# A change to a kernel

A Trainium2 kernel in raw Bass. Each change is traced through the code before it is run; then its result is given, and at the end why.

## The inputs

From the reference program:

~~~python
kernel_name = 'mk_flamingo_gated_d1_seqx_r8_e5e71d'
~~~

The reference program's inputs, by name, type and shape:

~~~text
x: float32 [32, 128, 128]
ctx_2048: float32 [32, 128, 256]
mask_BxS2_fk1: float32 [32, 128]
g_xattn: float32 [1]
g_ffn: float32 [1]
L0_xattn_W_src: float32 [256, 256]
L0_xattn_b_src: float32 [256]
L0_xattn_W_tgt: float32 [128, 128]
L0_xattn_b_tgt: float32 [128]
L0_xattn_W_out: float32 [128, 256]
L0_xattn_b_out: float32 [128]
L0_ffn_router_w: float32 [8, 128]
L0_ffn_w1: float32 [8, 128, 512]
L0_ffn_w2: float32 [8, 512, 128]
~~~

## The kernel

This version passes the check below. Parts that the changes do not touch are left out, as marked.

~~~python
from contextlib import ExitStack
import concourse.bass as bass
from concourse import mybir
F32 = mybir.dt.float32
BF16 = mybir.dt.bfloat16
U32 = mybir.dt.uint32
I32 = mybir.dt.int32
F32R = mybir.dt.float32r
ALU = mybir.AluOpType
ACT = mybir.ActivationFunctionType
AX = mybir.AxisListType
BATCH = 32
T = 128
D = 128
SRC = 256
FCH = SRC // 128
HEADS = 8
HD = D // HEADS
HALF = HEADS // 2
VPAD = 32
EXPERTS = 8
HID = 512
HCH = HID // 128
GROUP = 4
GROUPS = BATCH // GROUP
EPS = 1e-5
SCALE = float(HD) ** -0.5
MASKED = 1e30
LAG_PROJ = 4
LAG_SCORE = 5
LAG_ST = 6
LAG_PV = 7
LAG_O = 8
LAG_OUT = 3
LAG_ROUTE = 4
LAG_SEND = 5
DRAINED = GROUPS + LAG_SEND
ROW = D + 2
CAP = BATCH * T
REGION = CAP + 128
PICKS = 2 * BATCH * T
RING = 8
XRING = 4
LAG_UP = 1
LAG_DOWN = 2
SLOTS = PICKS // 128 + EXPERTS - 1
SPARE = SLOTS - PICKS // 128
NOWHERE = 1 << 20
SENDS = (range(0), range(0, 3), range(3, 6), range(6, 8))
KQ = 4
def each_step(eng, body):
    for g in range(DRAINED):
        for k in range(GROUP):
            body(g, k)
def sequence(g, k, lag):
    n = GROUP * g + (k - lag)
    if isinstance(n, int) and not 0 <= n < BATCH:
        return None
    return n
def group(g, lag):
    n = g - lag
    if isinstance(n, int) and not 0 <= n < GROUPS:
        return None
    return n
def outbox(G):
    shared = GROUPS - LAG_ROUTE
    if not isinstance(G, int) or G <= shared:
        return 0, G
    i = (G - shared) % 2
    return i, (G - shared - i) // 2 + (shared if i == 0 else 0)
def each_slot(eng, body):
    for r in range(RING):
        body(0, r)
    with eng.Fori(1, SLOTS // RING) as q:
        for r in range(RING):
            body(q, r)
    for n in range(SLOTS // RING * RING, SLOTS + LAG_DOWN):
        body(n // RING, n % RING)
def slot_of(q, r, lag):
    j = RING * q + (r - lag)
    if isinstance(j, int) and not 0 <= j < SLOTS:
        return None
    return j
def wait(eng, sem, value):
    if not isinstance(value, int) or value > 0:
        eng.wait_ge(sem, value)
def gated_cross_attention_moe(nc, x, ctxT, mask, weights, vectors, w1, w2, ident_c, tables_c,
                              integers_c, rows, picked, out):
    with ExitStack() as stack:
        def sb(name, shape, dt=F32):
            return stack.enter_context(nc.sbuf_tensor(name, shape, dt))
        def bank(name, cols=512):
            return stack.enter_context(nc.psum_tensor(name, [128, cols], F32))
        def sem(name):
            return stack.enter_context(nc.semaphore(name))
        ident = sb("ident", [128, 128])
        tables = sb("tables", [128, HEADS + SLOTS + EXPERTS + 128 + EXPERTS * EXPERTS])
# ... lines 98 to 103 left out
        dest = integers[:, 0:PICKS // 128].rearrange("p (b k) -> p b k", k=2)
        padmeta = integers[:, PICKS // 128:]
        strict_b = sb("strict_b", [128, 128], BF16)
        ones_b = sb("ones_b", [128, 128], BF16)
        padrow = sb("padrow", [128, ROW])
        regions = sb("regions", [128, EXPERTS])
        wts = sb("wts", [128, FCH * SRC + D + 2 * D + 128 + 3])
        wsrc = wts[:, 0:FCH * SRC].rearrange("p (c o) -> p c o", c=FCH)
        wtgt = wts[:, FCH * SRC:FCH * SRC + D]
        wout = wts[:, FCH * SRC + D:FCH * SRC + 3 * D]
        router = wts[:, FCH * SRC + 3 * D:FCH * SRC + 3 * D + 128]
        bkey = wts[:, FCH * SRC + 3 * D + 128:FCH * SRC + 3 * D + 129]
        bqry = wts[:, FCH * SRC + 3 * D + 129:FCH * SRC + 3 * D + 130]
        bval = wts[:, FCH * SRC + 3 * D + 130:]
        vecs = sb("vecs", [128, D + 2])
        bout = vecs[:, 0:D]
        gates = vecs[:, D:]
        wout_g = sb("wout_g", [128, 2, D])
        bout_g = sb("bout_g", [128, D])
        tgates = sb("tgates", [128, 2])
        w1s = sb("w1s", [128, EXPERTS, HID])
        w2s = sb("w2s", [128, EXPERTS, HCH, D])
        maskbc = sb("maskbc", [128, BATCH * T])
        maskn = sb("maskn", [BATCH, T])
        pen = sb("pen", [128, BATCH * T], BF16)
        pencol = sb("pencol", [128, BATCH])
        headcol = sb("headcol", [128, HALF])
        negident = sb("negident", [128, 128], F32R)
        scratch = sb("scratch", [128, 32])
        pscratch = sb("pscratch", [128, 32])
        ascratch = sb("ascratch", [128, 2])
        minus_half = sb("minus_half", [128, GROUP])
        xs = sb("xs", [128, BATCH, D])
        ctxs = sb("ctxs", [128, GROUP, FCH, T])
        xn = sb("xn", [128, GROUP, D])
        xnT = sb("xnT", [128, 2, T])
        kT = sb("kT", [128, KQ, T])
        qT = sb("qT", [128, KQ, T])
        kblk = sb("kblk", [128, KQ, HALF, T])
        qblk = sb("qblk", [128, KQ, HALF, T])
        vals = sb("vals", [128, 4, HEADS, VPAD])
        probT = sb("probT", [128, 2, HEADS, T])
        rowmax = sb("rowmax", [128, KQ, HEADS], F32R)
        oT = sb("oT", [128, 2, T])
        rsum = sb("rsum", [128, 2, HEADS])
        on = sb("on", [128, GROUP, D])
        onT = sb("onT", [128, GROUP, T])
        st1 = sb("st1", [128, GROUP, 6])
        mv1 = sb("mv1", [128, GROUP, 2])
        ve1 = sb("ve1", [128, GROUP])
        nm1 = sb("nm1", [128, GROUP])
        rs1 = sb("rs1", [128, GROUP])
        mr1 = sb("mr1", [128, GROUP])
        st2 = sb("st2", [128, GROUP, 6])
        mv2 = sb("mv2", [128, GROUP, 2])
# ... lines 159 to 177 left out
        before = sb("before", [128, EXPERTS], BF16)
# ... lines 179 to 203 left out
        yb = [half.rearrange("p (g b k d) -> p g b k d", b=GROUP, k=2, d=D)[:, g]
              for half in (w1s[:, :, :].rearrange("p e h -> p (e h)"), maskbc[:, :])
              for g in range(GROUPS // 2)]
        ps_ts = bank("ps_ts", 2 * 512)
        ps_st = bank("ps_st", 2 * 512)
        ps_score = [ps_ts[:, 0:512], ps_ts[:, 512:1024]]
        ps_xT = bank("ps_xT")
        ps_proj = bank("ps_proj")
        ps_o = bank("ps_o")
        ps_tail = bank("ps_tail")
        ps_y = [ps_proj, ps_o]
        ps_x = [ps_xT, ps_tail]
        s_ident = sem("s_ident")
# ... lines 217 to 219 left out
        s_mask0 = sem("s_mask0")
        s_mask = sem("s_mask")
        s_w1 = sem("s_w1")
        s_ffnw = sem("s_ffnw")
        s_x = sem("s_x")
        s_ctx = [sem(f"s_ctx{i}") for i in range(GROUP)]
        s_zero = sem("s_zero")
        s_pool0 = sem("s_pool0")
        s_gate = sem("s_gate")
        s_setup = sem("s_setup")
        s_ones = sem("s_ones")
        s_bias = sem("s_bias")
        s_pad0 = sem("s_pad0")
        s_pen = sem("s_pen")
        s_maskT = sem("s_maskT")
        s_pencol = sem("s_pencol")
        s_late = sem("s_late")
        s_st1 = sem("s_st1")
        s_nm1 = sem("s_nm1")
        s_ln1 = sem("s_ln1")
        s_rs1 = sem("s_rs1")
        s_mr1 = sem("s_mr1")
        s_xn = sem("s_xn")
        s_xb = sem("s_xb")
        s_xT = sem("s_xT")
        s_xnT = sem("s_xnT")
        s_proj = sem("s_proj")
        s_k = sem("s_k")
        s_q = sem("s_q")
        s_v = sem("s_v")
        s_xo = sem("s_xo")
        s_kblk = sem("s_kblk")
        s_qblk = sem("s_qblk")
        s_sc = sem("s_sc")
        s_max = sem("s_max")
        s_st = sem("s_st")
        s_exp = sem("s_exp")
        s_pv = sem("s_pv")
        s_oT = sem("s_oT")
        s_o = sem("s_o")
        s_rsum = sem("s_rsum")
        s_on = sem("s_on")
        s_onTp = sem("s_onTp")
        s_onT = sem("s_onT")
        s_oproj = sem("s_oproj")
        s_x2 = sem("s_x2")
        s_st2 = sem("s_st2")
        s_nm2 = sem("s_nm2")
        s_ln2 = sem("s_ln2")
        s_rs2 = sem("s_rs2")
        s_x2n = sem("s_x2n")
        s_x2Tp = sem("s_x2Tp")
        s_x2nT = sem("s_x2nT")
        s_xr = sem("s_xr")
        s_lg = sem("s_lg")
# ... lines 275 to 291 left out
        f_settled = sem("f_settled")
        s_yb = [sem(f"s_yb{i}") for i in range(GROUPS)]
        s_y1 = sem("s_y1")
        s_y2 = sem("s_y2")
        s_out = sem("s_out")
        ROUTE = 23
        SELECTED = 18
        STATS = 2 * GROUP
        POS = 5
        SEND = 16 * 2 * GROUP
        PLAN = 16
        PAD_ROWS = 3
        x_v = x.rearrange("b t d -> t b d")
        out_v = out.rearrange("b t d -> t b d")
        picked_v = picked.rearrange("(b t k) d -> t b k d", t=T, k=2)
        mask_v = mask.rearrange("b t -> (b t)").unsqueeze(0)
        M0 = 2 * GROUP * T
        ROWS = (slice(0, 64), slice(64, 128))
        def flat(ap):
            return ap.rearrange("p a b -> p (a b)")
        def heads(ap):
            return ap.rearrange("p (h s) -> p h s", h=HALF)
        def seqs(ap):
            return ap.rearrange("p (b s) -> p b s", b=GROUP)
        def experts_of(engine, first, count):
            at = (slot_exp[0:1, first:first + count] if isinstance(first, int)
                  else slot_exp[0:1, bass.ds(first, count)])
            _, values = nc.values_load_multi_w_load_instructions(
                at, engines=[engine], min_val=0, max_val=EXPERTS - 1,
                skip_runtime_bounds_check_because="the plan takes the minimum with the last expert")
            return [bass.ds(v, 1) for v in values]
        block = stack.enter_context(nc.Block())
        @block.sync
        def _(sp):
            def row_of(at, highest):
                return nc.values_load(
                    at, engines=[mybir.EngineType.SP], min_val=0, max_val=highest,
                    skip_runtime_bounds_check_because="no expert has more than CAP rows, and no "
                    "slot past an expert's last one starts behind SPARE slots of zeros")
            sp.dma_start(xs[:, 0:GROUP, :], x_v[:, 0:GROUP, :]).then_inc(s_x, 16)
            sp.dma_start(ident[:, :], ident_c).then_inc(s_ident, 16)
            sp.dma_start(wts[:, :], weights).then_inc(s_wts, 16)
            sp.dma_start(vecs[:, :], vectors.broadcast_to([128, D + 2])).then_inc(s_wts, 16)
            for b in range(2):
                sp.dma_start(ctxs[:, b, :, :], ctxT[:, b, :, :]).then_inc(s_ctx[b], 16)
            sp.dma_start(maskbc[:, 0:M0], mask_v[:, 0:M0].broadcast_to([128, M0])).then_inc(s_mask0, 16)
            sp.dma_start(tables[:, :], tables_c).then_inc(s_tables, 16)
            sp.dma_start(maskn[:, :], mask).then_inc(s_tables, 16)
# ... lines 340 to 344 left out
            def loads(g, more=True, experts=False):
                if more:
# ... lines 347 to 350 left out
                    sp.dma_start(maskbc[:, bass.ds(GROUP * T * (g + 1), GROUP * T)],
                                 mask_v[:, bass.ds(GROUP * T * (g + 1), GROUP * T)]
                                 .broadcast_to([128, GROUP * T])).then_inc(s_mask, 16)
                for b in range(GROUP):
                    sp.wait_ge(s_proj, GROUP * g + (b - GROUP + 1))
# ... lines 356 to 364 left out
            loads(2, experts=True)
            with sp.Fori(3, GROUPS - 1) as g:
                loads(g)
            loads(GROUPS - 1, more=False)
            for e in range(EXPERTS):
                sp.dma_start(w2s[:, e, :, :], w2[e, :, :].rearrange("(c p) d -> p c d", p=128)
                             ).then_inc(s_ffnw, 16)
            sp.wait_ge(s_pad0, 2)
            sp.dma_start(rows[EXPERTS * REGION:EXPERTS * REGION + 128 * SPARE, :]
                         .rearrange("(i p) c -> p i c", p=128),
                         padrow[:, :].unsqueeze(1).broadcast_to([128, SPARE, ROW])).then_inc(s_pads, 16)
            sp.wait_ge(s_plan, PAD_ROWS)
            for e in range(EXPERTS):
# ... lines 378 to 381 left out
            sp.wait_ge(s_pads, 16 * (1 + EXPERTS))
            for i, used in (outbox(GROUPS - 2), outbox(GROUPS - 1)):
                sp.wait_ge(s_send[i], SEND * (used + 1))
            for r in range(RING):
                sp.dma_start(xg[:, r, :], rows[bass.ds(first[r], 128), :]).then_inc(f_load[r], 16)
            def load(j, r):
                at = row_of(slot_row[0:1, j:j + 1] if isinstance(j, int)
                            else slot_row[0:1, bass.ds(j, 1)], (EXPERTS + 1) * REGION - 128)
                sp.wait_ge(f_send[r], 2 * (j - r))
                sp.dma_start(xg[:, r, :], rows[bass.ds(at, 128), :]).then_inc(f_load[r], 16)
# ... lines 392 to 396 left out
            for r in range(RING):
                sp.wait_ge(f_send[r], 16 * len(range(r, SLOTS, RING)))
            for G in range(GROUPS):
                sp.dma_start(yb[G], picked_v[:, GROUP * G:GROUP * (G + 1), :, :]).then_inc(s_yb[G], 16)
            sp.wait_ge(s_out, 16 * GROUPS)
        @block.gpsimd
        def _(pool):
            nc.gpsimd.memset(minus_half[:, :], -0.5).then_inc(s_zero, 1)
            nc.gpsimd.memset(vals[:, :, :, :], 0.0).then_inc(s_zero, 1)
            pool.wait_ge(s_zero, 2)
            nc.gpsimd.memset(vals[:, :, :, HD:HD + 1], 1.0).then_inc(s_pool0, 1)
            def step(g, k):
                G = group(g, 0)
                if k == 1 and G is not None:
                    pool.wait_ge(s_ln1, G + 1)
                    wait(pool, s_xn, GROUP * G)
                    nc.gpsimd.tensor_tensor(rs1[:, :], ve1[:, :], minus_half[:, :],
                                            ALU.pow).then_inc(s_rs1, 1)
                    pool.wait_ge(s_rs1, G + 1)
                    pool.wait_ge(s_nm1, G + 1)
                    nc.gpsimd.tensor_tensor(mr1[:, :], nm1[:, :], rs1[:, :], ALU.mult).then_inc(s_mr1, 1)
                G = group(g, LAG_OUT)
                if k == 2 and G is not None:
                    pool.wait_ge(s_ln2, G + 1)
                    wait(pool, s_x2n, GROUP * G)
                    nc.gpsimd.tensor_tensor(rs2[:, :], ve2[:, :], minus_half[:, :],
                                            ALU.pow).then_inc(s_rs2, 1)
                n = sequence(g, k, LAG_PROJ)
                if n is not None:
                    r = (k - LAG_PROJ) % KQ
                    if isinstance(n, int) and n == 0:
                        pool.wait_ge(s_late, 2)
                    pool.wait_ge(s_k, n + 1)
                    wait(pool, s_sc, n - 3)
                    nc.gpsimd.tensor_tensor(
                        kblk[:, r, :, :], kT[:, r, :].unsqueeze(1).broadcast_to([128, HALF, T]),
                        headcol[:, :].unsqueeze(2).broadcast_to([128, HALF, T]), ALU.mult).then_inc(s_kblk, 1)
                    pool.wait_ge(s_q, n + 1)
                    wait(pool, s_st, n - 3)
                    nc.gpsimd.tensor_tensor(
                        qblk[:, r, :, :], qT[:, r, :].unsqueeze(1).broadcast_to([128, HALF, T]),
                        headcol[:, :].unsqueeze(2).broadcast_to([128, HALF, T]), ALU.mult).then_inc(s_qblk, 1)
                G = group(g, 1)
                if k == 0 and G is not None:
                    if isinstance(G, int) and G == 0:
                        pool.wait_ge(s_mask0, 16)
                    wait(pool, s_mask, 16 * (G - 1))
                    cols = bass.ds(GROUP * T * G, GROUP * T)
                    nc.gpsimd.tensor_scalar(pen[:, cols], maskbc[:, cols], -1.0, MASKED,
                                            ALU.add, ALU.mult).then_inc(s_pen, 1)
                G = group(g, LAG_SEND)
                if SENDS[k] and G is not None:
                    i = outbox(G)[0]
                    pool.wait_ge(s_pos, POS * G + POS)
                    pool.wait_ge(s_rt, ROUTE * G + ROUTE)
                    pool.wait_ge(s_xr, 2 * G + 2)
                    settled()
                    for t in SENDS[k]:
                        pick, b = divmod(t, GROUP)
                        nc.gpsimd.indirect_dma_start(
                            out=rows, out_offset=bass.IndirectOffsetOnAxis(
                                ap=posi[:, i, pick, b:b + 1], axis=0),
                            in_=xr[:, i, pick, b, :], in_offset=None).then_inc(s_send[i], 16)
                G = group(g, 0)
                if k == 3 and G is not None:
                    if isinstance(g, int) and g == 0:
                        pool.wait_ge(s_setup, 3)
                        pool.wait_ge(s_tables, 32)
                    pool.wait_ge(s_xn, GROUP * G + GROUP)
                    nc.gpsimd.tensor_tensor(
                        xs[:, bass.ds(GROUP * G, GROUP), :], xs[:, bass.ds(GROUP * G, GROUP), :],
                        bout_g[:, :].unsqueeze(1).broadcast_to([128, GROUP, D]),
                        ALU.add).then_inc(s_xb, 1)
            bound = pool.to_reg(PICKS - 1)
            carriers = []
            def settled():
                carriers.append(None)
                c = len(carriers) % 32
                return nc.gpsimd.tensor_tensor(pscratch[0:1, c:c + 1], minus_half[0:1, 0:1],
                                               minus_half[0:1, 0:1], ALU.add)
            each_step(pool, step)
            def send(j, r):
                pool.wait_ge(f_y, j + 1)
                wait(pool, f_settled, j)
                settled().then_inc(f_settled, 1)
                nc.gpsimd.indirect_dma_start(
                    out=picked, out_offset=bass.IndirectOffsetOnAxis(
                        ap=xg[:, r, D + 1:D + 2].bitcast(I32), axis=0),
                    in_=yo[:, r, :], in_offset=None, bounds_check=bound,
                    oob_is_err=False).then_inc(f_send[r], 16)
            for r in range(RING):
                send(r, r)
            with pool.Fori(1, SLOTS // RING) as q:
                for r in range(RING):
                    send(RING * q + r, r)
# ... lines 492 to 494 left out
        def _(act):
            act.wait_ge(s_wts, 32)
            nc.scalar.activation(tgates[:, :], gates, ACT.Tanh).then_inc(s_gate, 1)
            def normalise(G, seqs_of):
                for b in seqs_of:
                    nc.scalar.activation(
                        xn[:, b, :], xs[:, bass.ds(GROUP * G + b, 1), :].rearrange("p o d -> p (o d)"),
                        ACT.Identity, bias=mr1[:, b:b + 1], scale=rs1[:, b:b + 1]).then_inc(s_xn, 1)
            def step(g, k):
                n = sequence(g, k, LAG_PROJ)
                if n is not None:
                    act.wait_ge(s_xT, n + 1)
                    wait(act, s_proj, n - 1)
                    nc.scalar.activation(xnT[:, (k - LAG_PROJ) % 2, :], ps_xT[:, 0:T],
                                         ACT.Copy).then_inc(s_xnT, 1)
                n = sequence(g, k, LAG_ST)
                if n is not None:
                    r = (k - LAG_ST) % 2
                    if isinstance(n, int) and n == 0:
                        act.wait_ge(s_pencol, 1)
                    act.wait_ge(s_st, n + 1)
                    wait(act, s_pv, n - 1)
                    nc.scalar.activation(
                        probT[:, r, :, :].rearrange("p (i a) t -> p i (a t)", a=2),
                        ps_st[:, :].rearrange("p (i c) -> p i c", c=2 * T), ACT.Exp, scale=SCALE,
                        bias=pencol[:, bass.ds(n, 1)]).then_inc(s_exp, 1)
                G = group(g, LAG_OUT)
                if k == 0 and G is not None:
                    act.wait_ge(s_onTp, G + 1)
                    wait(act, s_oproj, G)
                    nc.scalar.activation(flat(onT[:, :, :]), ps_tail[:, :], ACT.Copy).then_inc(s_onT, 1)
                n = sequence(g, k, LAG_PROJ)
                if n is not None:
                    act.wait_ge(s_proj, n + 1)
                    wait(act, s_st, n - 3)
                    nc.scalar.activation(kT[:, (k - LAG_PROJ) % KQ, :], ps_proj[:, 0:T], ACT.Identity,
                                         bias=bkey).then_inc(s_k, 1)
                    wait(act, s_pv, n - 3)
                    nc.scalar.activation(
                        vals[:, (k - LAG_PROJ) % 4, :, 0:HD],
                        ps_proj[:, 2 * T:3 * T].rearrange("p (h c) -> p h c", c=HD),
                        ACT.Copy).then_inc(s_v, 1)
                G = group(g, LAG_ROUTE)
                if k == 0 and G is not None:
                    act.wait_ge(s_x2Tp, G + 1)
                    wait(act, s_lg, G)
                    nc.scalar.activation(flat(x2nT[:, :, :]), ps_tail[:, :],
                                         ACT.Copy).then_inc(s_x2nT, 1)
                n = sequence(g, k, LAG_PV)
                if n is not None:
                    act.wait_ge(s_pv, n + 1)
                    wait(act, s_o, n)
                    nc.scalar.activation(flat(oT[:, :, :]), ps_o[:, 0:2 * T], ACT.Copy).then_inc(s_oT, 1)
                G = group(g, LAG_ROUTE)
                if k == 2 and G is not None:
                    act.wait_ge(s_rt, ROUTE * G + 2)
                    nc.scalar.activation(flat(lexp[:, :, :]), flat(lcen[:, :, :]),
                                         ACT.Exp).then_inc(s_lexp, 1)
                G = group(g, LAG_ROUTE)
                if k == 3 and G is not None:
                    box, used = outbox(G)
                    wait(act, s_send[box], SEND * used)
                    for i in range(2):
                        nc.scalar.activation(xr[:, box, i, :, 0:D], x2n[:, :, :],
                                             ACT.Copy).then_inc(s_xr, 1)
                G = group(g, 0)
                if k == 2 and G is not None:
                    act.wait_ge(s_mr1, G + 1)
                    wait(act, s_xT, GROUP * (G - 1) + 3)
                    normalise(G, range(3))
                if k == 3 and G is not None:
                    wait(act, s_xT, GROUP * G)
                    normalise(G, range(3, GROUP))
            each_step(act, step)
            nc.scalar.activation(ascratch[:, :], tgates[:, :], ACT.Gelu)
            def work(q, r):
                j = slot_of(q, r, 0)
                if j is not None:
                    act.wait_ge(f_xT, j + 1)
                    wait(act, f_up, j - XRING + 1)
                    nc.scalar.activation(xt[:, r % XRING, :], ps_x[r % 2][:, 0:128],
                                         ACT.Copy).then_inc(f_xt, 1)
                j = slot_of(q, r, LAG_UP)
                if j is not None:
                    i = (r - LAG_UP) % 2
                    act.wait_ge(f_up, j + 1)
                    wait(act, f_down, j - 1)
                    nc.scalar.activation(hid[:, i, :, :], heads(ps_score[i][:, :]),
                                         ACT.Gelu).then_inc(f_gelu, 1)
            each_slot(act, work)
            for G in range(GROUPS):
                act.wait_ge(s_y2, G + 1)
                act.dma_start(out_v[:, GROUP * G:GROUP * (G + 1), :],
                              xs[:, GROUP * G:GROUP * (G + 1), :]).then_inc(s_out, 16)
        @block.vector
        def _(dve):
            carriers = []
            def settled():
                carriers.append(None)
                c = len(carriers) % 32
                nc.vector.memset(scratch[:, c:c + 1], 0.0)
            def statistics(G, s, st, mv, ve, nm, done, used):
                wait(dve, used, GROUP * G)
                settled()
                for b in range(GROUP):
                    nc.vector.bn_stats(st[:, b, :], xs[:, bass.ds(GROUP * G + b, 1), :]
                                       .rearrange("p o d -> p (o d)")).then_inc(s, 1)
                dve.wait_ge(s, STATS * G + GROUP)
                settled()
                for b in range(GROUP):
                    nc.vector.bn_aggr(mv[:, b, :], st[:, b, :]).then_inc(s, 1)
                dve.wait_ge(s, STATS * G + STATS)
                nc.vector.tensor_scalar(nm[:, :], mv[:, :, 0], -1.0, None, ALU.mult).then_inc(done[0], 1)
                nc.vector.tensor_scalar(ve[:, :], mv[:, :, 1], EPS, None, ALU.add).then_inc(done[1], 1)
            def early_setup():
                dve.wait_ge(s_gate, 1)
                nc.vector.tensor_scalar(flat(wout_g[:, :, :]), wout, tgates[:, 0:1], None,
                                        ALU.mult).then_inc(s_setup, 1)
                nc.vector.tensor_scalar(bout_g[:, :], bout, tgates[:, 0:1], None,
                                        ALU.mult).then_inc(s_setup, 1)
                dve.wait_ge(s_tables, 32)
                dve.wait_ge(s_ident, 16)
                nc.vector.memset(ones_b[:, :], 1.0).then_inc(s_ones, 1)
                nc.vector.tensor_reduce(headcol[:, :], headmask.rearrange("p (i a) -> p a i", a=HALF), AX.X,
                                        ALU.add).then_inc(s_late, 1)
                nc.vector.tensor_scalar(negident[:, :], ident[:, :], -1.0, None, ALU.mult).then_inc(s_late, 1)
                dve.wait_ge(s_maskT, 1)
                nc.vector.tensor_scalar(pencol[:, :], ps_tail[:, D:D + BATCH], -1.0, MASKED,
                                        ALU.add, ALU.mult).then_inc(s_pencol, 1)
                dve.wait_ge(s_bias, 1)
                dve.wait_ge(s_setup, 2)
                nc.vector.tensor_tensor(bout_g[:, :], bout_g[:, :], ps_tail[:, 0:D],
                                        ALU.add).then_inc(s_setup, 1)
            def late_setup():
                nc.vector.memset(padrow[:, 0:D], 0.0).then_inc(s_pad0, 1)
                nc.vector.memset(before[:, :], 0.0).then_inc(s_late, 1)
                nc.vector.memset(rsum[:, :, :], 1.0).then_inc(s_late, 1)
                dve.wait_ge(s_tables, 32)
                dve.wait_ge(s_ints, 16)
                nc.vector.tensor_copy(padrow[:, D:ROW].bitcast(I32), padmeta).then_inc(s_pad0, 1)
                nc.vector.tensor_copy(strict_b[:, :], strict).then_inc(s_late, 1)
                nc.vector.tensor_scalar(regions[:, :], iota8, float(REGION), None, ALU.mult).then_inc(s_late, 1)
                dve.wait_ge(s_late, 6)
                settled()
            def routing(G):
                at = [0]
                def then(ins):
                    at[0] += 1
                    ins.then_inc(s_rt, 1)
                def done(count):
                    dve.wait_ge(s_rt, ROUTE * G + count)
                def per_expert(ap):
                    return ap.unsqueeze(2).broadcast_to([128, GROUP, EXPERTS])
                def first():
                    logits = seqs(ps_tail[:, :])[:, :, 0:EXPERTS]
# ... lines 650 to 668 left out
                    then(nc.vector.tensor_tensor(topp[:, :, :], top[:, :, 0:2],
                                                 linv[:, :].unsqueeze(2).broadcast_to([128, GROUP, 2]),
                                                 ALU.mult))
                def second():
                    assert at[0] == 14
                    experts = iota8.unsqueeze(1).broadcast_to([128, GROUP, EXPERTS])
                    done(14)
                    wait(dve, s_pos, POS * G)
# ... lines 677 to 685 left out
                def third():
                    done(17)
                    then(nc.vector.reciprocal(tinv[:, :], tsum[:, :]))
                    done(18)
                    then(nc.vector.tensor_reduce(picks[:, :], sel_b[:, :, :].rearrange("p b e -> p e b"),
                                                 AX.X, ALU.add))
                    done(19)
                    then(nc.vector.tensor_scalar(tw[:, :], tinv[:, :], tgates[:, 1:2], None, ALU.mult))
                    done(21)
                    assert at[0] == 21
                return first, second, third
            def label(G):
                box, used = outbox(G)
                wait(dve, s_send[box], SEND * used)
                nc.vector.tensor_copy(
                    xr[:, box, :, :, D + 1].bitcast(I32),
                    dest[:, bass.ds(GROUP * G, GROUP), :].rearrange("p b k -> p k b")).then_inc(s_rt, 1)
                dve.wait_ge(s_rt, ROUTE * G + 21)
                nc.vector.tensor_tensor(
                    xr[:, box, :, :, D].rearrange("p k b -> p b k"), topp[:, :, :],
                    tw[:, :].unsqueeze(2).broadcast_to([128, GROUP, 2]), ALU.mult).then_inc(s_rt, 1)
                dve.wait_ge(s_rt, ROUTE * G + ROUTE)
            def place_picks(G):
                dve.wait_ge(s_rank, G + 1)
                nc.vector.tensor_tensor(
                    place[:, :, :], ps_tail[:, 0:GROUP * EXPERTS].rearrange("p (b e) -> p b e", b=GROUP),
                    regions[:, :].unsqueeze(1).broadcast_to([128, GROUP, EXPERTS]),
                    ALU.add).then_inc(s_pos, 1)
            def position(G):
                dve.wait_ge(s_pos, POS * G + 1)
                nc.vector.tensor_tensor(
                    placed[:, :, :, :], sel[:, :, :, :],
                    place[:, :, :].unsqueeze(1).broadcast_to([128, 2, GROUP, EXPERTS]),
                    ALU.mult).then_inc(s_pos, 1)
                nc.vector.tensor_tensor(before[:, :], before[:, :], picks[:, :], ALU.add).then_inc(s_pos, 1)
                dve.wait_ge(s_pos, POS * G + 2)
# ... lines 722 to 726 left out
            def plan():
                at = [0]
                def then(ins):
                    at[0] += 1
                    ins.then_inc(s_plan, 1)
                    dve.wait_ge(s_plan, at[0])
# ... lines 733 to 735 left out
                then(nc.vector.tensor_copy(pad_row[:, :], prow[:, :]))
                then(nc.vector.tensor_scalar(srow[:, 0:BATCH], iota[:, 0:BATCH], 128.0, None, ALU.mult))
                then(nc.vector.tensor_tensor(
                    more[:, :, :], total[:, :].unsqueeze(2).broadcast_to([128, EXPERTS, BATCH]),
                    srow[:, 0:BATCH].unsqueeze(1).broadcast_to([128, EXPERTS, BATCH]), ALU.is_gt))
                then(nc.vector.tensor_reduce(nslots[:, :], more[:, :, :], AX.X, ALU.add))
                then(nc.vector.tensor_tensor(
                    upto[:, :, :], below,
                    nslots[:, :].unsqueeze(1).broadcast_to([128, EXPERTS, EXPERTS]), ALU.mult))
                then(nc.vector.tensor_reduce(ends[:, :], upto[:, :, :], AX.X, ALU.add))
                then(nc.vector.tensor_tensor(
                    past[:, :, :], iota[:, 0:SLOTS].unsqueeze(2).broadcast_to([128, SLOTS, EXPERTS]),
                    ends[:, :].unsqueeze(1).broadcast_to([128, SLOTS, EXPERTS]), ALU.is_ge))
                then(nc.vector.tensor_tensor(
# ... lines 750 to 761 left out
            def step(g, k):
                G = group(g, LAG_SEND)
# ... lines 764 to 766 left out
                if n is not None:
                    dve.wait_ge(s_sc, n + 1)
                    wait(dve, s_st, n - 3)
                    nc.vector.tensor_reduce(
# ... lines 771 to 774 left out
                if n is not None:
# ... lines 776 to 782 left out
                    nc.vector.tensor_tensor(
                        on[:, (k - LAG_O) % GROUP, :].rearrange("p (h c) -> p h c", c=HD),
                        o3[:, :, 0:HD], rsum[:, r, :].unsqueeze(2).broadcast_to([128, HEADS, HD]),
                        ALU.mult).then_inc(s_on, 1)
                if k == 3 and group(g, LAG_ROUTE) is not None:
                    parts[1]()
# ... lines 789 to 791 left out
                if n is not None:
# ... lines 793 to 799 left out
                    nc.vector.scalar_tensor_tensor(
                        qT[:, (k - LAG_PROJ) % KQ, :], ps_proj[:, T:2 * T], bqry, maskbc[:, cols],
                        ALU.add, ALU.mult).then_inc(s_q, 1)
                    dve.wait_ge(s_xb, g)
                    x1 = xs[:, bass.ds(n, 1), :].rearrange("p o d -> p (o d)")
                    nc.vector.tensor_tensor(x1, ps_proj[:, 3 * T:4 * T], x1, ALU.add).then_inc(s_xo, 1)
                G = group(g, LAG_SEND)
                if k == 0 and G is not None:
                    label(G)
                    position(G)
                G = group(g, LAG_OUT)
                if k == 3 and G is not None:
# ... lines 812 to 815 left out
                    for b in range(GROUP):
                        nc.vector.tensor_scalar(
                            x2n[:, b, :],
                            xs[:, bass.ds(GROUP * G + b, 1), :].rearrange("p o d -> p (o d)"),
                            nm2[:, b:b + 1], rs2[:, b:b + 1], ALU.add, ALU.mult).then_inc(s_x2n, 1)
                G = group(g, 0)
                if k == 0 and G is not None:
                    dve.wait_ge(s_x, 16 * (G + 1))
                    statistics(G, s_st1, st1, mv1, ve1, nm1, (s_nm1, s_ln1), s_xn)
                G = group(g, LAG_OUT)
# ... lines 826 to 832 left out
                G = group(g, LAG_ROUTE)
# ... lines 834 to 844 left out
            def work(q, r):
# ... lines 846 to 856 left out
                if j is not None:
# ... lines 858 to 860 left out
                    nc.vector.tensor_scalar(yo[:, i, :], ps_y[i % 2][:, 0:D], xg[:, i, D:D + 1], None,
                                            ALU.mult).then_inc(f_y, 1)
            each_slot(dve, work)
            for G in range(GROUPS):
# ... lines 865 to 870 left out
        def _(pe):
# ... lines 872 to 878 left out
            def step(g, k):
# ... lines 880 to 886 left out
                if n is not None:
# ... lines 888 to 894 left out
                    for h in range(HEADS):
                        last = nc.tensor.matmul(ps_st[:, h * T:(h + 1) * T],
                                                rowmax[:, r, h:h + 1].broadcast_to([128, 128]),
                                                negident[:, :], start=False, stop=h % HALF == HALF - 1)
                    last.then_inc(s_st, 1)
                n = sequence(g, k, LAG_SCORE)
                if n is not None:
                    r = (k - LAG_SCORE) % KQ
                    pe.wait_ge(s_kblk, n + 1)
                    pe.wait_ge(s_q, n + 1)
                    if isinstance(n, int) and n == 0:
# ... lines 906 to 911 left out
                    for h, rows_of in enumerate(ROWS):
                        first = 64 * h
                        last = nc.tensor.matmul(
                            ps_ts[:, 512 * h:512 * (h + 1)], ones_b[first:first + 1, :],
                            pen[first:first + 1, bass.ds(n * T, T)].unsqueeze(1).broadcast_to([1, HALF, T]),
                            start=False, stop=True)
                    last.then_inc(s_sc, 1)
                G = group(g, LAG_OUT)
                if k == 0 and G is not None:
                    pe.wait_ge(s_on, GROUP * G + GROUP)
                    wait(pe, s_pos, POS * (G - 2) + 1)
                    for b in range(GROUP):
                        last = nc.tensor.transpose(ps_tail[:, b * T:(b + 1) * T], on[:, b, :], ident[:, :])
                    last.then_inc(s_onTp, 1)
                n = sequence(g, k, LAG_O)
                if n is not None:
                    pe.wait_ge(s_oT, n + 1)
                    for h in range(2):
                        last = nc.tensor.transpose(ps_o[:, h * T:(h + 1) * T], oT[:, h, :], ident[:, :])
                    last.then_inc(s_o, 1)
                n = sequence(g, k, LAG_PROJ)
                if n is not None:
# ... lines 934 to 947 left out
                G = group(g, LAG_ROUTE)
                if k == 0 and G is not None:
                    pe.wait_ge(s_x2n, GROUP * G + GROUP)
                    pe.wait_ge(s_onT, min(G + 2, GROUPS) if isinstance(G, int) else G + 2)
                    wait(pe, s_pos, POS * (G - 1) + 1)
                    for b in range(GROUP):
                        last = nc.tensor.transpose(ps_tail[:, b * T:(b + 1) * T], x2n[:, b, :], ident[:, :])
                    last.then_inc(s_x2Tp, 1)
                G = group(g, LAG_OUT)
                if k == 1 and G is not None:
                    pe.wait_ge(s_onT, G + 1)
                    wait(pe, s_x2nT, G)
                    for b in range(GROUP):
                        last = nc.tensor.matmul(ps_tail[:, b * D:(b + 1) * D], onT[:, b, :],
                                                wout_g[:, 1, :], start=True, stop=True)
                    last.then_inc(s_oproj, 1)
                G = group(g, LAG_ROUTE)
                if k == 2 and G is not None:
                    pe.wait_ge(s_x2nT, G + 1)
                    wait(pe, s_x2, min(G + 2, GROUPS) if isinstance(G, int) else G + 2)
                    wait(pe, s_pos, POS * (G - 1) + 1)
                    for b in range(GROUP):
                        last = nc.tensor.matmul(ps_tail[:, b * 128:(b + 1) * 128], x2nT[:, b, :],
                                                router, start=True, stop=True)
                    last.then_inc(s_lg, 1)
                n = sequence(g, k, LAG_PV)
                if n is not None:
# ... lines 975 to 980 left out
                    for h in range(HEADS):
                        q = h % HALF
                        last = nc.tensor.matmul(
                            ps_o[VPAD * q:VPAD * (q + 1), (h // HALF) * T:(h // HALF + 1) * T],
                            vals[:, (k - LAG_PV) % 4, h, :], probT[:, r, h, :], start=True, stop=True)
                    last.then_inc(s_pv, 1)
                G = group(g, LAG_ROUTE)
                if k == 3 and G is not None:
                    pe.wait_ge(s_rt, ROUTE * G + SELECTED)
                    if isinstance(G, int) and G == 0:
                        pe.wait_ge(s_late, 6)
                    nc.tensor.matmul(ps_tail[:, 0:GROUP * EXPERTS], strict_b[:, :], flat(sel_b[:, :, :]),
                                     start=True, stop=False)
# ... lines 994 to 1002 left out
            each_step(pe, step)
            pe.wait_ge(s_pos, POS * GROUPS)
            nc.tensor.matmul(ps_tail[:, 0:EXPERTS], ones_b[:, :], before[:, :], start=True,
                             stop=True).then_inc(s_total, 1)
# ... lines 1007 to 1009 left out
            def work(q, r):
# ... lines 1011 to 1017 left out
                def expert(lag):
                    return turn["experts"][r - lag - turn["first"]]
# ... lines 1020 to 1025 left out
                if j is not None:
# ... lines 1027 to 1030 left out
                    for c in range(HCH):
                        last = nc.tensor.matmul(
                            ps_score[i][:, c * 128:(c + 1) * 128],
                            w1c[:, i, c * 128:(c + 1) * 128],
                            xt[:, (r - LAG_UP) % XRING, :], start=True, stop=True)
                    last.then_inc(f_up, 1)
                j = slot_of(q, r, LAG_DOWN)
                if j is not None:
# ... lines 1039 to 1042 left out
                    for c in range(HCH):
                        last = nc.tensor.matmul(ps_y[i][:, 0:D], hid[:, i, c, :],
                                                w2s[:, e, c, :].rearrange("p o d -> p (o d)"),
                                                start=(c == 0), stop=(c == HCH - 1))
                    last.then_inc(f_down, 1)
            each_slot(pe, work)
def kernel(x, ctx_2048, mask_BxS2_fk1, g_xattn, g_ffn, L0_xattn_W_src, L0_xattn_b_src,
# ... lines 1050 to 1058 left out
    def chunks(a):
        return np.concatenate([a[:128], a[128:]], axis=1)
    dest = np.arange(PICKS, dtype=np.int32).reshape(BATCH, T, 2).transpose(1, 0, 2).reshape(T, -1)
    arrays = {
# ... lines 1063 to 1071 left out
        "tables_c": np.concatenate([
            np.kron(np.eye(HEADS), np.ones((HD, 1))), np.tile(np.arange(SLOTS + EXPERTS), (128, 1)),
            np.triu(np.ones((128, 128)), 1),
            np.tile(np.tril(np.ones((EXPERTS, EXPERTS))).reshape(1, -1), (128, 1))],
            axis=1).astype(np.float32),
        "integers_c": np.concatenate([dest, np.tile(np.array([0, NOWHERE], np.int32), (128, 1))], axis=1),
# ... lines 1078 to 1080 left out
    args = {k: nc.dram_tensor(k, a.shape, mybir.dt.from_np(a.dtype), kind="ExternalInput").ap()
            for k, a in arrays.items()}
    out = nc.dram_tensor("out", [BATCH, T, D], F32, kind="ExternalOutput").ap()
    rows = nc.dram_tensor("rows", [(EXPERTS + 1) * REGION, ROW], F32, kind="Internal").ap()
    picked = nc.dram_tensor("picked", [PICKS, D], F32, kind="Internal").ap()
# ... lines 1086 to 1089 left out
~~~

## The check

Each version is built for the chip and then run in the instruction-level simulator with its race detector on. The run must end, and the outputs must be finite and agree with the reference within bounds. A version can fail by a data race, a semaphore race, a deadlock, NaN or inf, wrong values, a read of memory that it has not written, or a refusal by the build. The simulator fills memory that was never written with NaN and refuses most reads of bytes that still belong to an earlier tile.

## Change 1, to the kernel above

~~~diff
--- before.py
+++ after.py
@@ -63,11 +63,7 @@
         return None
     return n
 def outbox(G):
-    shared = GROUPS - LAG_ROUTE
-    if not isinstance(G, int) or G <= shared:
-        return 0, G
-    i = (G - shared) % 2
-    return i, (G - shared - i) // 2 + (shared if i == 0 else 0)
+    return G % 2, G // 2
 def each_slot(eng, body):
     for r in range(RING):
         body(0, r)
@@ -128,6 +124,7 @@
         pen = sb("pen", [128, BATCH * T], BF16)
         pencol = sb("pencol", [128, BATCH])
         headcol = sb("headcol", [128, HALF])
+        kbias = sb("kbias", [128, HALF])
         negident = sb("negident", [128, 128], F32R)
         scratch = sb("scratch", [128, 32])
         pscratch = sb("pscratch", [128, 32])
@@ -244,7 +241,7 @@
         s_xT = sem("s_xT")
         s_xnT = sem("s_xnT")
         s_proj = sem("s_proj")
-        s_k = sem("s_k")
+        s_kbias = sem("s_kbias")
         s_q = sem("s_q")
         s_v = sem("s_v")
         s_xo = sem("s_xo")
@@ -426,11 +423,6 @@
                     r = (k - LAG_PROJ) % KQ
                     if isinstance(n, int) and n == 0:
                         pool.wait_ge(s_late, 2)
-                    pool.wait_ge(s_k, n + 1)
-                    wait(pool, s_sc, n - 3)
-                    nc.gpsimd.tensor_tensor(
-                        kblk[:, r, :, :], kT[:, r, :].unsqueeze(1).broadcast_to([128, HALF, T]),
-                        headcol[:, :].unsqueeze(2).broadcast_to([128, HALF, T]), ALU.mult).then_inc(s_kblk, 1)
                     pool.wait_ge(s_q, n + 1)
                     wait(pool, s_st, n - 3)
                     nc.gpsimd.tensor_tensor(
@@ -528,7 +520,14 @@
                     act.wait_ge(s_proj, n + 1)
                     wait(act, s_st, n - 3)
                     nc.scalar.activation(kT[:, (k - LAG_PROJ) % KQ, :], ps_proj[:, 0:T], ACT.Identity,
-                                         bias=bkey).then_inc(s_k, 1)
+                                         bias=bkey)
+                    if isinstance(n, int) and n == 0:
+                        act.wait_ge(s_kbias, 1)
+                    for j in range(HALF):
+                        last = nc.scalar.activation(
+                            kblk[:, (k - LAG_PROJ) % KQ, j, :], ps_proj[:, 0:T], ACT.Identity,
+                            scale=headcol[:, j:j + 1], bias=kbias[:, j:j + 1])
+                    last.then_inc(s_kblk, 1)
                     wait(act, s_pv, n - 3)
                     nc.scalar.activation(
                         vals[:, (k - LAG_PROJ) % 4, :, 0:HD],
@@ -551,7 +550,7 @@
                     nc.scalar.activation(flat(lexp[:, :, :]), flat(lcen[:, :, :]),
                                          ACT.Exp).then_inc(s_lexp, 1)
                 G = group(g, LAG_ROUTE)
-                if k == 3 and G is not None:
+                if k == 1 and G is not None:
                     box, used = outbox(G)
                     wait(act, s_send[box], SEND * used)
                     for i in range(2):
@@ -618,6 +617,8 @@
                 nc.vector.tensor_reduce(headcol[:, :], headmask.rearrange("p (i a) -> p a i", a=HALF), AX.X,
                                         ALU.add).then_inc(s_late, 1)
                 nc.vector.tensor_scalar(negident[:, :], ident[:, :], -1.0, None, ALU.mult).then_inc(s_late, 1)
+                dve.wait_ge(s_late, 1)
+                nc.vector.tensor_scalar(kbias[:, :], headcol[:, :], bkey, None, ALU.mult).then_inc(s_kbias, 1)
                 dve.wait_ge(s_maskT, 1)
                 nc.vector.tensor_scalar(pencol[:, :], ps_tail[:, D:D + BATCH], -1.0, MASKED,
                                         ALU.add, ALU.mult).then_inc(s_pencol, 1)
~~~

### Trace

1. The hunks in order.
 - `outbox`: now `G % 2, G // 2`. It selects the half of `xr`, the half of `posi` and `s_send[0/1]`.
 - `kbias`: new SBUF tile [128, 4] F32.
 - `s_k` goes and `s_kbias` comes.
 - Pool: the `kblk` multiply goes, with its waits on `s_k` and `s_sc` and its increment of `s_kblk`.
 - ACT: `kT` loses its increment. Four activations write `kblk` from `ps_proj`, and the last increments `s_kblk`.
 - ACT: the `xr` copies move from k == 3 to k == 1.
 - DVE: a wait on `s_late` 1, then `kbias` is written with an increment of `s_kbias`.

2. `outbox` counts, with GROUPS = 8 and SEND = 16*2*4 = 128. G = 0..7 gives boxes 0,1,0,1,0,1,0,1 and used 0,0,1,1,2,2,3,3. Before filling, G = 2 waits for `s_send[0]` >= 128, which is all eight sends of G = 0. G = 5 waits for `s_send[1]` >= 256, the sends of G = 1 and 3. G = 7 waits for 384. SP waits for `SEND * (used + 1)` for G = 6 and 7, so 512 on each semaphore. Each box gets four groups of 128, so the counts agree and every send is covered.

3. Can increments of a later group fill a wait on `s_send`? Sends of G start after `pool.wait_ge(s_xr, 2 * G + 2)` and `s_rt` 23G+23. Both come after ACT and DVE have waited for the same box's previous groups. When `SEND * used` is awaited, only those sends can have incremented that semaphore, so no other increment can meet the wait.

4. Why did the old function keep one box up to G = 4? Its test `not isinstance(G, int)` fits a symbolic loop variable. Here `each_step` is plain Python, so G is an int everywhere. The declarations of `xr` and `posi` are in lines left out, so whether half 1 overlaps an early buffer cannot be read. The old code already used index 1 for G = 5 and 7, so the extent exists. Writes of `posi` in `position` are partly left out; `label(G)` runs before it on DVE and has waited for the box. The printed lines show no conflict.

5. `rows` in DRAM: sends of G and G-1 may now be in flight together. The eight sends within a group were already unordered, and each pick has its own position, so destinations are distinct. The Trainium skill's page on DMA demands uniqueness within a DMA, and that is untouched.

6. Moved `xr` copies, at g = G+4, k = 1. Is `x2n` complete? At k = 0 of the same g, ACT executed `act.wait_ge(s_x2Tp, G + 1)`, and PE issued those transposes after `s_x2n` >= 4G+4. So the four writes of group G are ordered before the copies. The overwrite for G+1 comes at g = G+4, k = 3 on DVE, with its waits in lines 812 to 815, left out. The copies now come earlier, which does not weaken a wait on `s_xr`.

7. Does the earlier `s_send` wait deadlock? For G = 4 it stands at g = 8, k = 1 and needs the sends of G = 2, made by Pool at g = 7, k = 1..3. Those need `s_xr` >= 6 (ACT, g = 6), plus `s_rt` and `s_pos` from DVE at g = 7, k = 0. Pool's own earlier waits in g = 7 are on `s_q`, `s_st` and `s_xn`, whose ACT work precedes g = 8. Under the old single box at k = 1, ACT would have awaited sends of the same g; with two boxes it does not. For G = 0 and 1 the value is 0 and `wait` emits nothing. No cycle in the printed lines.

8. `kbias` on DVE: `tensor_scalar(kbias, headcol, bkey, None, ALU.mult)`, with SBUF operands [128,4] and pointer [128,1], all starting at partition 0. `bkey` lies in `wts`; DVE has passed `s_gate`, which ACT raises after `s_wts` >= 32. `headcol` is the first increment of `s_late` and `negident` the second; all six printed increments come from DVE. Could `negident` meet the wait for 1? DVE is strict FIFO, and `position` waits for `POS * G + 2` with the third increment already issued, the same shape. The wait for 1 therefore means `headcol`.

9. ACT at n = 0 waits for `s_kbias` 1. DVE raises it after `s_gate`, `s_tables`, `s_ident` and `s_late`, none of which needs a later ACT instruction. Passing it also orders ACT's reads of `headcol`. Pool still has `s_late` 2 for its own read.

10. Values: `Identity(scale*in + bias)` with scale h_j and bias h_j*bkey gives h_j*(in + bkey). `headcol` sums disjoint 0/1 head columns, so it is 0 or 1. That equals the removed product. Output [128, T] F32 in SBUF, input in PSUM, pointer scale and bias: the form used in `normalise`, with a PSUM input that ACT may read.

11. `kblk` slot reuse: the lost wait was `s_sc` n-3. ACT now relies on `wait(act, s_st, n - 3)`. At n = 4, slot 0, it requires `s_st` >= 1. PE makes ST of sequence 0 at lag 6, after the scores at lag 5, and matmuls complete in program order. So the scores that read slot 0 are finished. At n = 31, slot 3, `s_st` >= 28 covers n = 27. Closed.

12. Lost `s_k`: who depended on it? Printed, only Pool. ST on PE is partly left out, but `kT` has no other plausible reader; it was ordered through Pool's `s_k` wait ahead of `s_qblk`. The new path: ACT writes `kT`, then four `kblk` activations, the last incrementing `s_kblk`; PE does `pe.wait_ge(s_kblk, n + 1)` in the score step, one step before ST. Is an unincremented ACT write covered by a later one's increment? The PSUM page of the Trainium skill calls ScalarE's queue strict FIFO and says engine-attached updates fire on completion. The accumulating counts already used across engines (PE waiting for `ROUTE * G + SELECTED`) depend on one engine finishing in order. The same argument covers `kblk` j = 0..2. No ACT instruction reads `kT` or `kblk`, so there is no same-engine read hazard.

13. `ps_proj` reuse by PE and DVE's waits on it (lines 934 to 947 and 793 to 799) are left out. ACT's new reads stand before `s_v`, so a wait on `s_v` covers them. Whether those lines named `s_k` cannot be read, and no printed line still names it.

14. Space: `kbias` adds 16 bytes per partition; one semaphore is swapped for another.

15. Weighing: no fault follows from the printed lines. The riskiest access is PE's read of `kT` and `kblk` j = 0..2 with only the last activation incrementing, closed by `last.then_inc(s_kblk, 1)` on an in-order engine and `pe.wait_ge(s_kblk, n + 1)`. Residual risk lies in unseen waits on `ps_proj` and in the placement of box 1. The forecast is a pass.

Verdict before the run: it passes the check (chance of passing: 73 in 100).

### Result

The version passed the check. It also gave the right result on a Trainium2 chip.

## Why change 1 passed

A near version deadlocked:

~~~text
DeadlockException: Deadlock detected!
simulate(): machine quiescent with 7 timeline(s) still parked — deadlock:
  Core 0: ACT waits for PL, PL waits for DVE, DVE waits for ACT.
  The program has branches, so an instruction said to be still to come may never run.
  Core 0: ACT is stuck at I-1489 (Activation, kernel.py:561): s_send0 (Sem166) is 48 and must be >= 128. PL I-673 (DMACopy, kernel.py:452) would add 16, but comes 5 instructions after I-665, where PL is stuck; 44 more instructions would add to it.
[cut]
~~~

From that version to this one:

~~~diff
--- before.py
+++ after.py
@@ -64,9 +64,5 @@
     return n
 def outbox(G):
-    shared = GROUPS - LAG_ROUTE
-    if not isinstance(G, int) or G <= shared:
-        return 0, G
-    i = (G - shared) % 2
-    return i, (G - shared - i) // 2 + (shared if i == 0 else 0)
+    return G % 2, G // 2
 def each_slot(eng, body):
     for r in range(RING):
~~~

The weak point is ACT's early refill of `xr`, moved to `if k == 1`. It runs in step g = G+4, one step before the same group's sends (`LAG_SEND` = 5).

The near version kept the old `outbox`, which puts G = 0 to 4 in box 0. For G = 1, at g = 5, k = 1, ACT waits for `s_send[0]` >= 128, all eight sends of G = 0. Pool makes those in the same g: `SENDS` gives three at k = 1, three at k = 2 and two at k = 3. The message shows 48, exactly the three of k = 1. It also counts 45 instructions still to come, which is the old box 0 total (six groups, 48 sends) less three. ACT cannot go on to k = 2, DVE waits for ACT, and Pool waits for DVE before its k = 2 sends. Which semaphore holds Pool at I-665 is not named; likely it is `s_q` or `s_ln2`.

`return G % 2, G // 2` breaks the loop. G = 1 gets box 1 with used 0, so `wait` emits nothing. G = 2 at g = 6 awaits sends made in g = 5. The earlier passing kernel was protected by `k == 3`: there ACT stood late enough for Pool to reach its last sends. The rule comes from the code's queue order and the message: a wait must not need work that is queued behind the waiter's own later output.

The trace in hindsight. Step 7 decided it: with one box ACT "would have awaited sends of the same g", the near version's deadlock. One statement there is false: "Pool's own earlier waits in g = 7 are on `s_q`, `s_st` and `s_xn`". Pool also waits in that g on `s_ln1`, `s_nm1`, `s_rs1`, `s_ln2`, `s_x2n`, `s_mask`, `s_pos`, `s_rt` and `s_xr`. The conclusion stands. Step 15 named the `kT`/`kblk` reads as riskiest, although the near run failed at the `xr` boxes. Steps 4, 12 and 13 rested on left-out lines: the place of box 1, the readers of `kT`, and the waits on `ps_proj`. The pass settles for this program that no unseen line still needs `s_k`, and that the checker found no conflict there.

To carry over. When a buffer refill is moved earlier in a software-pipelined step, compute for the first reuse which step and sub-step issues the awaited sends, and check that the issuing engine can reach them without anything the waiting engine does after the wait. Do this together with the function that chooses the buffer, since the number of groups between reuses sets how early the wait may stand.
